# A change to a kernel

A Trainium2 kernel in Tile for eight cores. Each change is traced through the code before it is run; then its result is given, and at the end why.

## The inputs

From the reference program:

~~~python
kernel_name = 'mk_xattn_seq_d2_seqx_r4_21ef65'
~~~

The reference program's inputs, by name, type and shape, before any split over the cores:

~~~text
x: bfloat16 [4, 512, 320]
ctx_2048: bfloat16 [4, 1024, 512]
fside_S_0: bfloat16 [512]
L0_xattn_W_q: bfloat16 [320, 320]
L0_xattn_W_k: bfloat16 [512, 320]
L0_xattn_W_v: bfloat16 [512, 320]
L0_xattn_W_k_ip: bfloat16 [512, 320]
L0_xattn_W_v_ip: bfloat16 [512, 320]
L0_xattn_W_out: bfloat16 [320, 320]
L0_xattn_b_out: bfloat16 [320]
L1_xattn_Wq: bfloat16 [320, 320]
L1_xattn_Wk: bfloat16 [320, 512]
L1_xattn_Wv: bfloat16 [320, 512]
L1_xattn_Wk_ip: bfloat16 [320, 512]
L1_xattn_Wv_ip: bfloat16 [320, 512]
L1_xattn_Wo: bfloat16 [320, 320]
L1_xattn_bo: bfloat16 [320]
~~~

## The kernel

This version passes the check below. Lines that stand in the diff are not repeated here, as marked.

~~~python
import numpy as np
import ml_dtypes
import concourse.bass as bass
from concourse import mybir
ACT = mybir.ActivationFunctionType
ALU = mybir.AluOpType
# ... lines 7 to 258 stand in the diff
            nc.gpsimd.memset(onesf[:], 1.0)
            pn = mm_ps([128, NIP])
            for k in range(4):
                mmul(pn[:], onesf[:], sq[:, k, :], start=(k == 0), stop=(k == 3))
            n2 = wp.tile([128, NIP], F32, name="n2")
# ... lines 264 to 452 stand in the diff
~~~

## The check

Each version is built for the chip and then run in the instruction-level simulator with its race detector on. The run must end, and the outputs must be finite and agree with the reference within bounds. A version can fail by a data race, a semaphore race, a deadlock, NaN or inf, wrong values, a read of memory that it has not written, or a refusal by the build. The simulator fills memory that was never written with NaN and refuses most reads of bytes that still belong to an earlier tile. Tile gives a tile its slot at its first write; tiles of one tag take their slots in the order in which the code first writes them, while other ready work may be reordered; a deadlock over slots is found when the kernel is built.

## Change 1, to the kernel above

~~~diff
--- before.py
+++ after.py
@@ -7,252 +7,267 @@
 AX = mybir.AxisListType
 BF = mybir.dt.bfloat16
 F32 = mybir.dt.float32
-H, D, C, E, T, NQ = 20, 16, 320, 512, 1024, 256
+H, C, CH, E, T, NQ = 10, 320, 160, 512, 1024, 512
 NIP, TXT1 = 4, 77
+NT = 4
 GROUP = [list(range(8))]
-KT = [(0, 128), (128, 128), (256, 64)]
+KT = [(0, 112), (112, 112), (224, 96)]
+AB = ("core_a", "core_b")
 def input_shard_spec():
     return {
-        "x": (("core_a", "core_b"), "hbm", None),
-        "ctx_2048": (("core_a", "core_b"), None, None),
-        "fside_S_0": ("hbm",),
+        "x": (AB, None, None),
+        "ctx_2048": (AB, None, None),
+        "L0_xattn_W_q": (None, "hbm"),
+        "L0_xattn_W_k": (None, "hbm"),
+        "L0_xattn_W_v": (None, "hbm"),
+        "L0_xattn_W_k_ip": (None, "hbm"),
+        "L0_xattn_W_v_ip": (None, "hbm"),
+        "L0_xattn_W_out": ("hbm", None),
+        "L1_xattn_Wq": ("hbm", None),
+        "L1_xattn_Wk": ("hbm", None),
+        "L1_xattn_Wv": ("hbm", None),
+        "L1_xattn_Wk_ip": ("hbm", None),
+        "L1_xattn_Wv_ip": ("hbm", None),
+        "L1_xattn_Wo": (None, "hbm"),
     }
 def _consts():
     p = np.arange(128)
     ident = np.eye(128)
     par = np.stack([(p // 16) % 2 == 0, (p // 16) % 2 == 1], 1)
-    bdm = np.zeros((128, 3, H))
-    for j in range(3):
-        for r in range(128):
-            h = (j * 128 + r) // 16
-            if h < H:
-                bdm[r, j, h] = 1
-    bdv = np.zeros((128, C))
+    bd = np.zeros((128, 2, H))
+    for r in range(128):
+        if r < 32:
+            bd[r, 0, r // 16] = 1
+        bd[r, 1, 2 + r // 16] = 1
+    bdv = np.zeros((128, CH))
     for h in range(H):
         bdv[h * 4:h * 4 + 4, h * 16:h * 16 + 16] = 1
     rows = np.stack([p < 124, p < TXT1, p >= TXT1], 1)
-    return np.concatenate(
-        [ident, par, bdm.reshape(128, 60), bdv, rows], 1
-    ).astype(np.float32)
+    return np.concatenate([ident, par, bd.reshape(128, 2 * H), bdv, rows], 1).astype(ml_dtypes.bfloat16)
 def kernel(tc, ins, outs):
     nc = tc.nc
     out = outs[0]
     x = ins["x"][0]
     ctx = ins["ctx_2048"][0]
-    msk = ins["fside_S_0"]
     cst_np = _consts()
     NCST = cst_np.shape[1]
     cst_d = nc.inline_tensor(cst_np, "cst_tab")
+    mmul = nc.tensor.matmul
+    pid = nc.vector.partition_id()
+    pslot = nc.vector.snap((pid // 2) * 2, min_val=0, max_val=6)
     with (
         tc.sbuf_pool(name="const", bufs=1) as cp,
         tc.sbuf_pool(name="work", bufs=2) as wp,
-        tc.sbuf_pool(name="pp", bufs=3) as ppool,
+        tc.sbuf_pool(name="pp", bufs=2) as ppool,
         tc.psum_pool(name="ps", bufs=2) as ps,
     ):
-        xn = cp.tile([128, 2, C], BF, name="xn")
+        def load_w(name, src, eng, pad=96):
+            t = cp.tile([128, 4, pad + CH], BF, name=name)
+            eng.dma_start(out=t[:, :, pad:pad + CH], in_=src.rearrange("(k p) c -> p k c", p=128))
+            return t
+        def load_c(name, src, eng, pad):
+            n = src.shape[1]
+            t = cp.tile([112, 3, pad + n], BF, name=name)
+            eng.dma_start(out=t[:, 0:2, pad:], in_=src[0:224, :].rearrange("(k p) c -> p k c", p=112))
+            eng.dma_start(out=t[0:96, 2, pad:], in_=src[224:320, :])
+            return t
+        def load_80(name, src, eng):
+            t = cp.tile([80, 2, src.shape[1]], BF, name=name)
+            eng.dma_start(out=t[:], in_=src.rearrange("(k p) c -> p k c", p=80))
+            return t
+        cst = cp.tile([128, NCST], BF, name="cst")
+        nc.scalar.dma_start(out=cst[:], in_=cst_d[:, :])
+        xn = cp.tile([128, NT, C], BF, name="xn")
         nc.scalar.dma_start(out=xn[:], in_=x.rearrange("(t p) c -> p t c", p=128))
-        cst = cp.tile([128, NCST], F32, name="cst")
-        nc.scalar.dma_start(out=cst[:], in_=cst_d[:, :])
         ET = cp.tile([128, 4, T], BF, name="ET")
         for i in range(4):
             nc.sync.dma_start_transpose(
                 out=ET[:, :, i * 256:(i + 1) * 256], in_=ctx[i * 256:(i + 1) * 256, :])
-        def load_w(name, src, eng):
-            t = cp.tile([128, 4, C], BF, name=name)
-            eng.dma_start(out=t[:], in_=src.rearrange("(k p) c -> p k c", p=128))
-            return t
-        def load_c(name, src, eng):
-            t = cp.tile([128, 3, C], BF, name=name)
-            eng.dma_start(out=t[:, 0:2, :], in_=src[0:256, :].rearrange("(k p) c -> p k c", p=128))
-            eng.dma_start(out=t[0:64, 2, :], in_=src[256:320, :])
-            return t
+        wq0 = load_c("wq0", ins["L0_xattn_W_q"], nc.scalar, 96)
         wk0 = load_w("wk0", ins["L0_xattn_W_k"], nc.scalar)
-        wq0 = load_c("wq0", ins["L0_xattn_W_q"], nc.scalar)
-        wv0 = load_w("wv0", ins["L0_xattn_W_v"], nc.scalar)
+        wv0 = cp.tile([128, 4, CH + NIP], BF, name="wv0")
+        nc.scalar.dma_start(out=wv0[:, :, 0:CH], in_=ins["L0_xattn_W_v"].rearrange("(k p) c -> p k c", p=128))
         EN = cp.tile([128, 8, E], BF, name="EN")
         nc.gpsimd.memset(EN[96:128, 7, :], 0.0)
-        nc.scalar.dma_start(out=EN[:, 0:7, :], in_=ctx[0:896, :].rearrange("(c p) e -> p c e", p=128))
+        nc.scalar.dma_start(out=EN[:, 0:4, :], in_=ctx[0:512, :].rearrange("(c p) e -> p c e", p=128))
+        nc.scalar.dma_start(out=EN[:, 4:7, :], in_=ctx[512:896, :].rearrange("(c p) e -> p c e", p=128))
         nc.scalar.dma_start(out=EN[0:124, 7, :], in_=ctx[896:1020, :])
-        wki0 = load_w("wki0", ins["L0_xattn_W_k_ip"], nc.gpsimd)
-        wvi0 = load_w("wvi0", ins["L0_xattn_W_v_ip"], nc.gpsimd)
-        wo0 = load_c("wo0", ins["L0_xattn_W_out"], nc.gpsimd)
+        wk1 = cp.tile([128, 4, 256], BF, name="wk1")
+        wk1i = cp.tile([128, 4, 256], BF, name="wk1i")
+        wv1 = cp.tile([128, 4, 2, CH], BF, name="wv1")
+        nc.sync.dma_start_transpose(out=wk1[:, :, 96:256], in_=ins["L1_xattn_Wk"][:, :])
+        nc.sync.dma_start_transpose(out=wk1i[:, :, 96:256], in_=ins["L1_xattn_Wk_ip"][:, :])
+        nc.sync.dma_start_transpose(out=wv1[:, :, 0, :], in_=ins["L1_xattn_Wv"][:, :])
+        nc.sync.dma_start_transpose(out=wv1[:, :, 1, :], in_=ins["L1_xattn_Wv_ip"][:, :])
+        wki0 = load_w("wki0", ins["L0_xattn_W_k_ip"], nc.sync)
+        wvi0 = load_w("wvi0", ins["L0_xattn_W_v_ip"], nc.sync, 0)
+        wo0 = load_80("wo0", ins["L0_xattn_W_out"], nc.sync)
+        wq1n = load_80("wq1n", ins["L1_xattn_Wq"], nc.sync)
+        wo1n = load_c("wo1n", ins["L1_xattn_Wo"], nc.sync, 0)
         b0 = cp.tile([128, C], BF, name="b0")
-        nc.gpsimd.dma_start(out=b0[:], in_=ins["L0_xattn_b_out"][:].partition_broadcast(128))
+        nc.sync.dma_start(out=b0[:], in_=ins["L0_xattn_b_out"][:].partition_broadcast(128))
         b1 = cp.tile([128, C], BF, name="b1")
-        nc.gpsimd.dma_start(out=b1[:], in_=ins["L1_xattn_bo"][:].partition_broadcast(128))
-        mk = cp.tile([128, 2], BF, name="mk")
-        nc.gpsimd.dma_start(out=mk[:], in_=msk[:].rearrange("(t p) -> p t", p=128))
-        w1 = {}
-        for nm in ("Wk", "Wk_ip", "Wv", "Wv_ip"):
-            t = cp.tile([128, 4, C], BF, name="t" + nm)
-            nc.sync.dma_start_transpose(out=t[:], in_=ins["L1_xattn_" + nm][:, :])
-            w1[nm] = t
-        wq1n = load_c("wq1n", ins["L1_xattn_Wq"], nc.gpsimd)
-        wo1n = load_c("wo1n", ins["L1_xattn_Wo"], nc.gpsimd)
-        identb = cp.tile([128, 128], BF, name="identb")
-        nc.vector.tensor_copy(identb[:], cst[:, 0:128])
-        par = cst[:, 128:130]
-        bdm = cst[:, 130:190].rearrange("p (j h) -> p j h", j=3)
-        bdv = cst[:, 190:510]
-        rm124, rmt, rmi = cst[:, 510:511], cst[:, 511:512], cst[:, 512:513]
+        nc.sync.dma_start(out=b1[:], in_=ins["L1_xattn_bo"][:].partition_broadcast(128))
+        mk = cp.tile([128, NT], BF, name="mk")
+        nc.sync.dma_start(out=mk[:], in_=ins["fside_S_0"][:].rearrange("(t p) -> p t", p=128))
+        identb = cst[:, 0:128]
+        bd = cst[:, 130:150].rearrange("p (j h) -> p j h", j=2)
+        bdv = cst[:, 150:310]
+        msk = cp.tile([128, 5], F32, name="msk")
+        nc.vector.tensor_copy(msk[:, 0:2], cst[:, 128:130])
+        nc.vector.tensor_copy(msk[:, 2:5], cst[:, 310:313])
+        rm124, rmt, rmi = msk[:, 2:3], msk[:, 3:4], msk[:, 4:5]
+        halfc = cp.tile([128, H], F32, name="halfc")
+        nc.gpsimd.memset(halfc[:], -0.5)
+        warm = cp.tile([128, 1], F32, name="warm")
+        nc.scalar.activation(warm[:], halfc[:, 0:1], ACT.Exp)
         def mm_ps(shape, dt=F32):
-            return ps.tile(shape, dt, name="mm", tag="mm")
-        def s_ps(shape):
-            return ps.tile(shape, F32, name="s", tag="s")
+            return ps.tile(shape, dt, name="mm", tag="mm", bufs=2)
+        def s_ps():
+            return ps.tile([128, 2, 2, 128], F32, name="s", tag="s", bufs=4)
         def x_ps(shape):
-            return ps.tile(shape, F32, name="xx", tag="xx")
-        mmul = nc.tensor.matmul
-        def transpose_w(name, src):
-            dst = cp.tile([128, 3, C], BF, name=name)
-            for j, (o, n) in enumerate(KT):
-                pt = mm_ps([128, C], BF)
-                for i, (oi, m) in enumerate(KT):
-                    nc.tensor.transpose(pt[0:n, oi:oi + m], src[0:m, i, o:o + n], identb[0:m, 0:m])
-                nc.vector.tensor_copy(dst[0:n, j, :], pt[0:n, :])
-            return dst
-        xT = cp.tile([128, 3, NQ], BF, name="xT")
-        for j, (o, n) in enumerate(KT):
-            pt = mm_ps([128, NQ], BF)
-            for t in range(2):
-                nc.tensor.transpose(pt[0:n, t * 128:t * 128 + 128], xn[:, t, o:o + n], identb[:])
-            nc.vector.tensor_copy(xT[0:n, j, :], pt[0:n, :])
-        xb = cp.tile([128, 2, C], F32, name="xb")
-        for t in range(2):
-            nc.gpsimd.tensor_tensor(xb[:, t, :], xn[:, t, :], b0[:], ALU.add)
-        qT0 = cp.tile([128, 3, NQ], BF, name="qT0")
-        qbd0 = cp.tile([128, 3, 2, NQ], BF, name="qbd0")
-        for j, (o, n) in enumerate(KT):
-            pq = mm_ps([128, NQ])
-            for k, (ok, m) in enumerate(KT):
-                mmul(pq[0:n, :], wq0[0:m, k, o:o + n], xT[0:m, k, :], start=(k == 0), stop=(k == 2))
-            nc.vector.tensor_copy(qT0[0:n, j, :], pq[0:n, :])
-            for a in range(2):
-                nc.vector.tensor_scalar(qbd0[0:n, j, a, :], pq[0:n, :], par[0:n, a:a + 1], None, ALU.mult)
-        K0T = cp.tile([128, 3, T], BF, name="K0T")
-        K1T = cp.tile([128, 3, T], BF, name="K1T")
+            return ps.tile(shape, F32, name="xx", tag="xx", bufs=2)
         ev = [0]
         def evac(o_, i_):
             ev[0] += 1
-            if ev[0] % 2:
-                nc.scalar.copy(o_, i_)
-            else:
-                nc.vector.tensor_copy(o_, i_)
-        def vevac(o_, i_):
-            nc.vector.tensor_copy(o_, i_)
-        def kproj0(j, half, ev_=evac):
-            o, n = KT[j]
+            (nc.scalar.copy if ev[0] % 2 else nc.vector.tensor_copy)(o_, i_)
+        def rep(t, eng=nc.vector):
+            n = t.shape[1]
+            p = t.shape[0]
+            eng.tensor_copy(t[:, :, 0:96].rearrange("p k (r c) -> p k r c", r=3),
+                            t[:, :, 96:128].unsqueeze(2).broadcast_to([p, n, 3, 32]))
+        rep(wq0)
+        rep(wk0)
+        xT = cp.tile([112, 3, NQ], BF, name="xT")
+        for j, (o, n) in enumerate(KT):
+            pt = mm_ps([128, NQ], BF)
+            for t in range(NT):
+                nc.tensor.transpose(pt[0:n, t * 128:t * 128 + 128], xn[:, t, o:o + n], identb)
+            evac(xT[0:n, j, :], pt[0:n, :])
+        qbd0 = cp.tile([128, 2, 2, NQ], BF, name="qbd0")
+        for j in range(2):
+            pq = mm_ps([128, NQ])
+            for k, (ok, m) in enumerate(KT):
+                mmul(pq[:], wq0[0:m, k, j * 128:j * 128 + 128], xT[0:m, k, :], start=(k == 0), stop=(k == 2))
+            nc.vector.tensor_scalar(qbd0[:, j, 0, :], pq[:], msk[:, 0:1], None, ALU.mult)
+            nc.scalar.activation(qbd0[:, j, 1, :], pq[:], ACT.Copy, scale=msk[:, 1:2])
+        K0T = cp.tile([128, 2, T], BF, name="K0T")
+        K1T = cp.tile([128, 2, T], BF, name="K1T")
+        def kproj0(j, half):
             pk = mm_ps([128, 512])
             for k in range(4):
-                mmul(pk[0:n, :], wk0[:, k, o:o + n], ET[:, k, half * 512:half * 512 + 512],
+                mmul(pk[:], wk0[:, k, j * 128:j * 128 + 128], ET[:, k, half * 512:half * 512 + 512],
                      start=(k == 0), stop=(k == 3))
-            ev_(K0T[0:n, j, half * 512:half * 512 + 512], pk[0:n, :])
+            evac(K0T[:, j, half * 512:half * 512 + 512], pk[:])
         def kproj1(j, half):
-            o, n = KT[j]
             pk = mm_ps([128, 512])
             st = 0
+            js = slice(j * 128, j * 128 + 128)
             if half == 0:
                 for k in range(4):
-                    mmul(pk[0:n, 0:TXT1], w1["Wk"][:, k, o:o + n], ET[:, k, 0:TXT1], start=(k == 0), stop=(k == 3))
+                    mmul(pk[:, 0:TXT1], wk1[:, k, js], ET[:, k, 0:TXT1], start=(k == 0), stop=(k == 3))
                 st = TXT1
             for k in range(4):
-                mmul(pk[0:n, st:512], w1["Wk_ip"][:, k, o:o + n], ET[:, k, half * 512 + st:half * 512 + 512],
+                mmul(pk[:, st:512], wk1i[:, k, js], ET[:, k, half * 512 + st:half * 512 + 512],
                      start=(k == 0), stop=(k == 3))
-            vevac(K1T[0:n, j, half * 512:half * 512 + 512], pk[0:n, :])
+            evac(K1T[:, j, half * 512:half * 512 + 512], pk[:])
         ipT = cp.tile([128, 4, NIP], BF, name="ipT")
-        nc.vector.tensor_copy(ipT[:], ET[:, :, 1020:1024])
         ET7 = cp.tile([128, 4, 128], BF, name="ET7")
-        nc.vector.tensor_copy(ET7[:, :, 0:124], ET[:, :, 896:1020])
-        nc.vector.memset(ET7[:, :, 124:128], 0.0)
         VX = cp.tile([128, 8, H, 21], BF, name="VX")
-        nc.gpsimd.memset(VX[:, :, :, 20:21], 1.0)
-        nc.gpsimd.tensor_scalar(VX[:, 7, :, 20:21], VX[:, 7, :, 20:21], rm124, None, ALU.mult)
         V1 = cp.tile([128, 8, H, 17], BF, name="V1")
         V1c = cp.tile([128, H, 2, 17], BF, name="V1c")
-        nc.gpsimd.memset(V1[:, :, :, 16:17], 1.0)
-        nc.gpsimd.memset(V1c[:, :, :, 16:17], 1.0)
-        nc.gpsimd.tensor_scalar(V1c[:, :, 0, 16:17], V1c[:, :, 0, 16:17], rmt, None, ALU.mult)
-        nc.gpsimd.tensor_scalar(V1c[:, :, 1, 16:17], V1c[:, :, 1, 16:17], rmi, None, ALU.mult)
-        def vproj0(c, ev_=evac):
-            pv = mm_ps([128, C + NIP])
+        def vprep():
+            nc.vector.tensor_copy(wv0[:, :, CH:CH + NIP], ET[:, :, 1020:1024])
+            nc.vector.tensor_copy(ipT[:], ET[:, :, 1020:1024])
+            nc.vector.tensor_copy(ET7[:, :, 0:124], ET[:, :, 896:1020])
+            nc.vector.memset(ET7[:, :, 124:128], 0.0)
+            nc.gpsimd.memset(VX[:, :, :, 20:21], 1.0)
+            nc.gpsimd.tensor_scalar(VX[:, 7, :, 20:21], VX[:, 7, :, 20:21], rm124, None, ALU.mult)
+            nc.gpsimd.memset(V1[:, :, :, 16:17], 1.0)
+            nc.gpsimd.memset(V1c[:, :, :, 16:17], 1.0)
+            nc.gpsimd.tensor_scalar(V1c[:, :, 0, 16:17], V1c[:, :, 0, 16:17], rmt, None, ALU.mult)
+            nc.gpsimd.tensor_scalar(V1c[:, :, 1, 16:17], V1c[:, :, 1, 16:17], rmi, None, ALU.mult)
+        def vproj0(c):
+            pv = mm_ps([128, CH + NIP])
             for k in range(4):
                 lt = ET7[:, k, :] if c == 7 else ET[:, k, c * 128:c * 128 + 128]
-                mmul(pv[:, 0:C], lt, wv0[:, k, :], start=(k == 0), stop=(k == 3))
-            for k in range(4):
-                lt = ET7[:, k, :] if c == 7 else ET[:, k, c * 128:c * 128 + 128]
-                mmul(pv[:, C:C + NIP], lt, ipT[:, k, :], start=(k == 0), stop=(k == 3))
-            ev_(VX[:, c, :, 0:16], pv[:, 0:C].rearrange("p (h d) -> p h d", h=H))
-            nc.vector.tensor_copy(VX[:, c, :, 16:20], pv[:, C:C + NIP].unsqueeze(1).broadcast_to([128, H, NIP]))
+                mmul(pv[:], lt, wv0[:, k, :], start=(k == 0), stop=(k == 3))
+            evac(VX[:, c, :, 0:16], pv[:, 0:CH].rearrange("p (h d) -> p h d", h=H))
+            nc.vector.tensor_copy(VX[:, c, :, 16:20], pv[:, CH:CH + NIP].unsqueeze(1).broadcast_to([128, H, NIP]))
         def vproj1(c):
-            pv = mm_ps([128, C])
-            for k in range(4):
-                mmul(pv[:], ET[:, k, c * 128:c * 128 + 128], w1["Wv_ip"][:, k, :], start=(k == 0), stop=(k == 3))
-            pvr = pv[:].rearrange("p (h d) -> p h d", h=H)
             if c == 0:
-                nc.vector.tensor_scalar(V1c[:, :, 1, 0:16], pvr, rmi, None, ALU.mult)
-                pv2 = mm_ps([128, C])
+                pv = mm_ps([128, 2, CH])
                 for k in range(4):
-                    mmul(pv2[:], ET[:, k, 0:128], w1["Wv"][:, k, :], start=(k == 0), stop=(k == 3))
-                nc.vector.tensor_scalar(V1c[:, :, 0, 0:16], pv2[:].rearrange("p (h d) -> p h d", h=H), rmt, None, ALU.mult)
+                    mmul(pv[:], ET[:, k, 0:128], wv1[:, k], start=(k == 0), stop=(k == 3))
+                for i, m in enumerate((rmt, rmi)):
+                    nc.vector.tensor_scalar(V1c[:, :, i, 0:16], pv[:, i].rearrange("p (h d) -> p h d", h=H), m, None, ALU.mult)
             else:
-                vevac(V1[:, c, :, 0:16], pvr)
-        for half in range(2):
-            kproj0(0, half)
-        def qk_exp(KTt, qbd, qoff, g):
-            j = g // 2
-            rts = [2 * (g % 2), 2 * (g % 2) + 1]
-            P = ppool.tile([128, 4, 2, 2, 2, 128], BF, name="P", tag="P")
-            for cpair in range(4):
-                s = s_ps([128, 2, 2, 2, 128])
-                for c in range(2):
-                    for r, rt in enumerate(rts):
-                        ch = cpair * 2 + c
-                        mmul(s[:, r, c, :, :],
-                             KTt[32 * rt:32 * rt + 32, j, ch * 128:ch * 128 + 128],
-                             qbd[32 * rt:32 * rt + 32, j, :, qoff:qoff + 128],
-                             start=True, stop=True)
-                nc.scalar.activation(P[:, cpair], s[:], ACT.Exp, scale=0.25)
-                yield None
-            yield P
-        def pv0_head(P, h, XX, st):
-            r, a = (h % 4) // 2, h % 2
+                pv = mm_ps([128, CH])
+                for k in range(4):
+                    mmul(pv[:], ET[:, k, c * 128:c * 128 + 128], wv1[:, k, 1, :], start=(k == 0), stop=(k == 3))
+                evac(V1[:, c, :, 0:16], pv[:].rearrange("p (h d) -> p h d", h=H))
+        def p_tiles(lay):
+            return [ppool.tile([128, 8, 2, 128], BF, name=f"P{lay}_{r}", tag=f"P{lay}_{r}") for r in range(5)]
+        def qk_block(KTt, qbd, qo, blk, Ps):
+            ss = [s_ps() for _ in range(4)]
+            j = 0 if blk == 0 else 1
+            for c in range(2):
+                for r in range(4):
+                    ch = 2 * r + c if blk == 0 else 2 * (blk - 1) + c
+                    mmul(ss[r][:, c], KTt[32 * r:32 * r + 32, j, ch * 128:ch * 128 + 128],
+                         qbd[32 * r:32 * r + 32, j, :, qo:qo + 128], start=True, stop=True)
+            for r in range(4):
+                dst = Ps[0][:, 2 * r:2 * r + 2] if blk == 0 else Ps[1 + r][:, 2 * blk - 2:2 * blk]
+                nc.scalar.activation(dst, ss[r][:], ACT.Exp, scale=0.25)
+        def pslice(Ps, h, ch):
+            return Ps[h // 2][:, ch, h % 2, :]
+        def pv0_head(Ps, h, XX, hx, st):
             u = mm_ps([128, 512])
             for ch in range(8):
-                lt = P[:, ch // 2, r, ch % 2, a, :]
+                lt = pslice(Ps, h, ch)
                 mmul(u[:], lt, EN[:, ch, :], start=(ch == 0), stop=(ch == 7))
-                mmul(XX[:, h, :], lt, VX[:, ch, h, :], start=(ch == 0), stop=(ch == 7), skip_group_check=True)
+                mmul(XX[:, hx, :], lt, VX[:, ch, h, :], start=(ch == 0), stop=(ch == 7), skip_group_check=True)
             nc.vector.bn_stats(st[:, h, :], u[:])
-        def pv1_head(P, h, O1):
-            r, a = (h % 4) // 2, h % 2
-            hh = h % 10
-            for ch in range(8):
-                lt = P[:, ch // 2, r, ch % 2, a, :]
-                if ch == 0:
-                    mmul(O1[:, hh, :, :], lt, V1c[:, h, :, :], start=True, stop=False, skip_group_check=True)
-                else:
-                    mmul(O1[:, hh, 1, :], lt, V1[:, ch, h, :], start=False, stop=(ch == 7), skip_group_check=True)
-        kibd = cp.tile([128, 3, H, NIP], BF, name="kibd")
-        vibd = cp.tile([80, C], BF, name="vibd")
+        def pv1(Ps, h, ch, O1, start, stop):
+            lt = pslice(Ps, h, ch)
+            if ch == 0:
+                mmul(O1[:, h, :, :], lt, V1c[:, h, :, :], start=start, stop=stop, skip_group_check=True)
+            else:
+                mmul(O1[:, h, 1, :], lt, V1[:, ch, h, :], start=start, stop=stop, skip_group_check=True)
+        kibd = cp.tile([128, 2, H, NIP], BF, name="kibd")
+        vibd = cp.tile([128, CH], BF, name="vibd")
         invn = cp.tile([128, NIP], F32, name="invn")
-        halfc = cp.tile([128, H], F32, name="halfc")
-        nc.gpsimd.memset(halfc[:], -0.5)
-        ones_b = cp.tile([128, 128], BF, name="ones_b")
-        nc.gpsimd.memset(ones_b[:], 1.0)
-        def ip_prep():
-            for j, (o, n) in enumerate(KT):
+        pipz = [cp.tile([128, 128], BF, name=f"pipz{t}") for t in range(NT)]
+        wq1 = cp.tile([112, 3, 256], BF, name="wq1")
+        wo1 = cp.tile([80, 2, C], BF, name="wo1")
+        xb = cp.tile([128, NT, C], F32, name="xb")
+        wkr = {}
+        def ip_prep0():
+            nc.gpsimd.memset(wki0[:, :, 0:96], 0.0)
+            for t in range(NT):
+                nc.gpsimd.memset(pipz[t][:], 0.0)
+            for t in range(NT):
+                nc.gpsimd.tensor_tensor(xb[:, t, :], xn[:, t, :], b0[:], ALU.add)
+        def ip_prep1():
+            for j in range(2):
                 pk = mm_ps([128, NIP])
                 for k in range(4):
-                    mmul(pk[0:n, :], wki0[:, k, o:o + n], ipT[:, k, :], start=(k == 0), stop=(k == 3))
-                kt = wp.tile([128, NIP], F32, name="kt")
-                nc.vector.tensor_copy(kt[0:n, :], pk[0:n, :])
+                    lt = wki0[:, k, 96:224] if j == 0 else wki0[:, k, 128:256]
+                    mmul(pk[:], lt, ipT[:, k, :], start=(k == 0), stop=(k == 3))
+                kt = wp.tile([128, NIP], BF, name="kt")
+                nc.vector.tensor_copy(kt[:], pk[:])
                 nc.vector.tensor_tensor(
-                    kibd[0:n, j], kt[0:n, :].unsqueeze(1).broadcast_to([n, H, NIP]),
-                    bdm[0:n, j, :].unsqueeze(2).broadcast_to([n, H, NIP]), ALU.mult)
-            iprep = wp.tile([128, 4, H, NIP], BF, name="iprep")
-            nc.vector.tensor_copy(iprep[:], ipT[:].unsqueeze(2).broadcast_to([128, 4, H, NIP]))
-            pv = mm_ps([80, C])
+                    kibd[:, j], kt[:].unsqueeze(1).broadcast_to([128, H, NIP]),
+                    bd[:, j, :].unsqueeze(2).broadcast_to([128, H, NIP]), ALU.mult)
+        def ip_prep2():
+            iprep = wp.tile([128, 4, 128], BF, name="iprep")
+            nc.vector.memset(iprep[:], 0.0)
+            nc.vector.tensor_copy(iprep[:, :, 0:40].rearrange("p k (h n) -> p k h n", h=H),
+                                  ipT[:].unsqueeze(2).broadcast_to([128, 4, H, NIP]))
+            pv = mm_ps([128, CH])
             for k in range(4):
-                mmul(pv[:], iprep[:, k].rearrange("p h n -> p (h n)"), wvi0[:, k, :], start=(k == 0), stop=(k == 3))
-            nc.vector.tensor_tensor(vibd[:], pv[:], bdv[0:80, :], ALU.mult)
+                mmul(pv[:], iprep[:, k], wvi0[:, k, :], start=(k == 0), stop=(k == 3))
+            nc.vector.tensor_tensor(vibd[:], pv[:], bdv, ALU.mult)
             sq = wp.tile([128, 4, NIP], F32, name="sq")
             nc.vector.tensor_tensor(sq[:], ipT[:], ipT[:], ALU.mult)
             onesf = wp.tile([128, 128], F32, name="onesf")
@@ -264,189 +279,212 @@
             nc.vector.tensor_scalar(n2[:], pn[:], 1e-24, None, ALU.max)
             nc.gpsimd.tensor_tensor(invn[:], n2[:], halfc[:, 0:NIP], ALU.pow)
             nc.vector.tensor_scalar(invn[:], invn[:], 0.5, None, ALU.mult)
-        x1s = []
-        qbd1s = []
-        def att_to_T(att, extra):
-            pt = mm_ps([128, 3, 128])
+        def w_prep_q():
             for j, (o, n) in enumerate(KT):
-                mmul(pt[0:n, j, :], att[:, o:o + n], identb[:], start=True, stop=(extra is None), skip_group_check=True)
-                if extra is not None:
-                    mmul(pt[0:n, j, :], extra[0][:, o:o + n], extra[1][:], start=False, stop=True, skip_group_check=True)
-            aT = wp.tile([128, 3, 128], BF, name="aT")
-            vevac(aT[:, 0:2, :], pt[:, 0:2, :])
-            vevac(aT[0:64, 2, :], pt[0:64, 2, :])
+                pt = mm_ps([128, CH], BF)
+                for i in range(2):
+                    nc.tensor.transpose(pt[0:n, i * 80:i * 80 + 80], wq1n[:, i, o:o + n], identb[0:80, 0:80])
+                nc.vector.tensor_copy(wq1[0:n, j, 96:256], pt[0:n, :])
+            rep(wq1)
+        def w_prep_o():
+            for i in range(2):
+                pt = mm_ps([128, C], BF)
+                for j, (o, n) in enumerate(KT):
+                    nc.tensor.transpose(pt[0:80, o:o + n], wo1n[0:n, j, i * 80:i * 80 + 80], identb[0:n, 0:n])
+                nc.vector.tensor_copy(wo1[:, i, :], pt[0:80, :])
+        x1s, qbd1s = {}, {}
+        def att_to_T(att, pipT):
+            pt = mm_ps([80, 2, 128])
+            for i in range(2):
+                mmul(pt[:, i, :], att[:, i * 80:i * 80 + 80], identb, start=True, stop=(pipT is None), skip_group_check=True)
+                if pipT is not None:
+                    mmul(pt[:, i, :], vibd[:, i * 80:i * 80 + 80], pipT[:], start=False, stop=True, skip_group_check=True)
+            aT = wp.tile([80, 2, 128], BF, name="aT")
+            nc.vector.tensor_copy(aT[:], pt[:])
             return aT
-        def finish0(t, XX, st):
+        def ip_scores(t):
             qo = t * 128
-            X = wp.tile([128, H, 21], F32, name="X")
-            nc.vector.tensor_copy(X[:], XX[:])
-            rz = wp.tile([128, H], F32, name="rz")
-            nc.vector.reciprocal(rz[:], X[:, :, 20])
-            att = wp.tile([128, C], BF, name="att")
-            nc.vector.tensor_tensor(att[:].rearrange("p (h d) -> p h d", h=H), X[:, :, 0:16],
-                                    rz[:].unsqueeze(2).broadcast_to([128, H, 16]), ALU.mult)
-            m2 = wp.tile([128, H, 2], F32, name="m2")
-            mean = st[:].rearrange("p h (a b) -> p h a b", a=2)[:, :, :, 1]
-            cv = st[:].rearrange("p h (a b) -> p h a b", a=2)[:, :, :, 2]
-            nc.vector.tensor_tensor(m2[:], mean, mean, ALU.mult)
-            nc.vector.scalar_tensor_tensor(m2[:], m2[:], 256.0, cv, ALU.mult, ALU.add)
-            n2 = wp.tile([128, H], F32, name="nu2")
+            pp_ = mm_ps([128, H, NIP])
+            n = 0
+            for j in range(2):
+                for a in range(2):
+                    mmul(pp_[:], qbd0[:, j, a, qo:qo + 128], kibd[:, j], start=(n == 0), stop=(n == 3))
+                    n += 1
+            sc = wp.tile([128, H, NIP], F32, name="ipsc")
+            nc.vector.tensor_scalar(sc[:], pp_[:], 0.25, None, ALU.mult)
+            return sc
+        def ip_piece(t, XX, st, sc, att, h0, h1):
+            n = h1 - h0
+            rz = wp.tile([128, n], F32, name=f"rz{h0}")
+            nc.vector.reciprocal(rz[:], XX[:, :, 20])
+            nc.vector.tensor_tensor(att[:, h0 * 16:h1 * 16].rearrange("p (h d) -> p h d", h=n), XX[:, :, 0:16],
+                                    rz[:].unsqueeze(2).broadcast_to([128, n, 16]), ALU.mult)
+            m2 = wp.tile([128, n, 2], F32, name=f"m2{h0}")
+            sv = st[:, h0:h1, :].rearrange("p h (a b) -> p h a b", a=2)
+            nc.vector.tensor_tensor(m2[:], sv[:, :, :, 1], sv[:, :, :, 1], ALU.mult)
+            nc.vector.scalar_tensor_tensor(m2[:], m2[:], 256.0, sv[:, :, :, 2], ALU.mult, ALU.add)
+            n2 = wp.tile([128, n], F32, name=f"nu2{h0}")
             nc.vector.tensor_tensor(n2[:], m2[:, :, 0], m2[:, :, 1], ALU.add)
             nc.vector.tensor_tensor(n2[:], n2[:], rz[:], ALU.mult)
             nc.vector.tensor_tensor(n2[:], n2[:], rz[:], ALU.mult)
             nc.vector.tensor_scalar(n2[:], n2[:], 1e-24, None, ALU.max)
-            rn = wp.tile([128, H], F32, name="rn")
-            nc.gpsimd.tensor_tensor(rn[:], n2[:], halfc[:], ALU.pow)
-            nc.vector.tensor_tensor(rn[:], rn[:], rz[:], ALU.mult)
-            pip_ps = mm_ps([128, H, NIP])
-            for j, (o, n) in enumerate(KT):
-                mmul(pip_ps[:], qT0[0:n, j, qo:qo + 128], kibd[0:n, j], start=(j == 0), stop=(j == 2))
-            f = wp.tile([128, H, NIP], F32, name="f")
-            nc.vector.tensor_tensor(f[:], X[:, :, 16:20], rn[:].unsqueeze(2).broadcast_to([128, H, NIP]), ALU.mult)
-            nc.vector.tensor_tensor(f[:], f[:], invn[:].unsqueeze(1).broadcast_to([128, H, NIP]), ALU.mult)
-            nc.vector.scalar_tensor_tensor(f[:], pip_ps[:], 0.25, f[:], ALU.mult, ALU.add)
-            mx = wp.tile([128, H], F32, name="mx")
+            rn = wp.tile([128, n], F32, name=f"rn{h0}")
+            nc.gpsimd.tensor_tensor(rn[:], n2[:], halfc[:, 0:n], ALU.pow)
+            f = wp.tile([128, n, NIP], F32, name=f"f{h0}")
+            nc.vector.tensor_tensor(f[:], XX[:, :, 16:20], rz[:].unsqueeze(2).broadcast_to([128, n, NIP]), ALU.mult)
+            nc.vector.tensor_tensor(f[:], f[:], invn[:].unsqueeze(1).broadcast_to([128, n, NIP]), ALU.mult)
+            nc.vector.tensor_tensor(f[:], f[:], rn[:].unsqueeze(2).broadcast_to([128, n, NIP]), ALU.mult)
+            nc.vector.tensor_tensor(f[:], f[:], sc[:, h0:h1, :], ALU.add)
+            mx = wp.tile([128, n], F32, name=f"mx{h0}")
             nc.vector.reduce_max(mx[:], f[:], axis=AX.X)
-            nc.vector.tensor_tensor(f[:], f[:], mx[:].unsqueeze(2).broadcast_to([128, H, NIP]), ALU.subtract)
+            nc.vector.tensor_tensor(f[:], f[:], mx[:].unsqueeze(2).broadcast_to([128, n, NIP]), ALU.subtract)
             nc.scalar.activation(f[:], f[:], ACT.Exp)
-            sm = wp.tile([128, H], F32, name="sm")
+            sm = wp.tile([128, n], F32, name=f"sm{h0}")
             nc.vector.reduce_sum(sm[:], f[:], axis=AX.X)
             nc.vector.reciprocal(sm[:], sm[:])
             nc.vector.tensor_scalar(sm[:], sm[:], mk[:, t:t + 1], None, ALU.mult)
-            pip = wp.tile([128, H, NIP], BF, name="pip")
-            nc.vector.tensor_tensor(pip[:], f[:], sm[:].unsqueeze(2).broadcast_to([128, H, NIP]), ALU.mult)
-            ptp = mm_ps([80, 128], BF)
-            nc.tensor.transpose(ptp[:], pip[:].rearrange("p h n -> p (h n)"), identb[:])
-            pipT = wp.tile([80, 128], BF, name="pipT")
-            vevac(pipT[:], ptp[:])
-            aT = att_to_T(att, (vibd, pipT))
+            nc.vector.tensor_tensor(pipz[t][:, h0 * 4:h1 * 4].rearrange("p (h n) -> p h n", h=n), f[:],
+                                    sm[:].unsqueeze(2).broadcast_to([128, n, NIP]), ALU.mult)
+        def finish0(t, att):
+            ptp = mm_ps([128, 128], BF)
+            nc.tensor.transpose(ptp[:], pipz[t][:], identb)
+            pipT = wp.tile([128, 128], BF, name="pipT")
+            nc.vector.tensor_copy(pipT[:], ptp[:])
+            aT = att_to_T(att, pipT)
             po = mm_ps([128, C])
-            for j, (o, n) in enumerate(KT):
-                mmul(po[:], aT[0:n, j, :], wo0[0:n, j, :], start=(j == 0), stop=(j == 2))
-            x1 = wp.tile([128, C], F32, name="x1")
-            nc.vector.tensor_tensor(x1[:], po[:], xb[:, t, :], ALU.add)
+            for i in range(2):
+                mmul(po[:], aT[:, i, :], wo0[:, i, :], start=(i == 0), stop=(i == 1))
+            pb = wp.tile([128, C], BF, name="pb")
+            nc.vector.tensor_copy(pb[:], po[:])
+            xch = wp.tile([128, 8, C], BF, name="xch")
+            with tc.collective(replica_groups=GROUP, shared_outs=[xch[:]], sems=1) as cc:
+                (recv,) = cc.sems
+                inc = cc.remote_dma_broadcast_einops(xch[:], pb[:], remote_sem=recv, repeat="R p f -> S p R f")
+                cc.wait_inc(recv, inc, acquire=[xch[:]])
+            x1 = wp.tile([128, C], F32, name="x1", bufs=3)
+            mine = xch[:, bass.ds(pslot, 2), :]
+            nc.vector.tensor_tensor(x1[:], mine[:, 0, :], xb[:, t, :], ALU.add)
+            nc.vector.tensor_tensor(x1[:], mine[:, 1, :], x1[:], ALU.add)
             x1b = wp.tile([128, C], BF, name="x1b")
             nc.vector.tensor_copy(x1b[:], x1[:])
-            nc.gpsimd.tensor_tensor(x1[:], x1[:], b1[:], ALU.add)
             ptx = mm_ps([128, 3, 128], BF)
             for j, (o, n) in enumerate(KT):
-                nc.tensor.transpose(ptx[0:n, j, :], x1b[:, o:o + n], identb[:])
-            x1T = wp.tile([128, 3, 128], BF, name="x1T")
-            vevac(x1T[:, 0:2, :], ptx[:, 0:2, :])
-            vevac(x1T[0:64, 2, :], ptx[0:64, 2, :])
-            qbd1 = wp.tile([128, 3, 2, 128], BF, name="qbd1")
-            pq = mm_ps([128, 3, 128])
-            for j, (o, n) in enumerate(KT):
+                nc.tensor.transpose(ptx[0:n, j, :], x1b[:, o:o + n], identb)
+            x1T = wp.tile([112, 3, 128], BF, name="x1T")
+            nc.vector.tensor_copy(x1T[:, 0:2, :], ptx[0:112, 0:2, :])
+            nc.vector.tensor_copy(x1T[0:96, 2, :], ptx[0:96, 2, :])
+            qbd1 = wp.tile([128, 2, 2, 128], BF, name="qbd1")
+            pq = mm_ps([128, 2, 128])
+            for j in range(2):
                 for k, (ok, m) in enumerate(KT):
-                    mmul(pq[0:n, j, :], wq1[0:m, k, o:o + n], x1T[0:m, k, :], start=(k == 0), stop=(k == 2))
+                    mmul(pq[:, j, :], wq1[0:m, k, j * 128:j * 128 + 128], x1T[0:m, k, :], start=(k == 0), stop=(k == 2))
             for a in range(2):
-                nc.vector.tensor_scalar(qbd1[:, 0:2, a, :], pq[:, 0:2, :], par[:, a:a + 1], None, ALU.mult)
-                nc.vector.tensor_scalar(qbd1[0:64, 2, a, :], pq[0:64, 2, :], par[0:64, a:a + 1], None, ALU.mult)
-            x1s.append(x1)
-            qbd1s.append(qbd1)
-        atts1 = {}
-        def norm1(t, O1, half):
-            if half == 0:
-                atts1[t] = wp.tile([128, C], BF, name="att1")
-            att = atts1[t]
-            rz = wp.tile([128, 10, 2], F32, name="rz1")
+                nc.vector.tensor_scalar(qbd1[:, :, a, :], pq[:], msk[:, a:a + 1], None, ALU.mult)
+            nc.gpsimd.tensor_tensor(x1[:], x1[:], b1[:], ALU.add)
+            x1s[t] = x1
+            qbd1s[t] = qbd1
+        every = cp.tile([128, NT, 8, C], BF, name="every")
+        def finish1(t, O1):
+            rz = wp.tile([128, H, 2], F32, name="rz1")
             nc.vector.reciprocal(rz[:], O1[:, :, :, 16])
-            o = wp.tile([128, 10, 2, 16], F32, name="o1")
-            nc.vector.tensor_tensor(o[:], O1[:, :, :, 0:16], rz[:].unsqueeze(3).broadcast_to([128, 10, 2, 16]), ALU.mult)
-            nc.vector.tensor_tensor(att[:, half * 160:half * 160 + 160].rearrange("p (h d) -> p h d", h=10),
-                                    o[:, :, 0, :], o[:, :, 1, :], ALU.add)
-        every = cp.tile([128, 2, 8, C], BF, name="every")
-        def finish1(t):
-            aT = att_to_T(atts1[t], None)
+            o = wp.tile([128, H, 2, 16], F32, name="o1")
+            nc.vector.tensor_tensor(o[:], O1[:, :, :, 0:16], rz[:].unsqueeze(3).broadcast_to([128, H, 2, 16]), ALU.mult)
+            att = wp.tile([128, CH], BF, name="att1")
+            nc.vector.tensor_tensor(att[:].rearrange("p (h d) -> p h d", h=H), o[:, :, 0, :], o[:, :, 1, :], ALU.add)
+            aT = att_to_T(att, None)
             po = mm_ps([128, C])
-            for j, (o, n) in enumerate(KT):
-                mmul(po[:], aT[0:n, j, :], wo1[0:n, j, :], start=(j == 0), stop=(j == 2))
+            for i in range(2):
+                mmul(po[:], aT[:, i, :], wo1[:, i, :], start=(i == 0), stop=(i == 1))
             ob = wp.tile([128, C], BF, name="ob")
-            nc.vector.tensor_tensor(ob[:], po[:], x1s[t][:], ALU.add)
+            nc.vector.scalar_tensor_tensor(ob[:], x1s[t][:], 0.5, po[:], ALU.mult, ALU.add)
             with tc.collective(replica_groups=GROUP, shared_outs=[every[:, t]], sems=1) as cc:
                 (recv,) = cc.sems
                 inc = cc.remote_dma_broadcast_einops(every[:, t], ob[:], remote_sem=recv, repeat="R p f -> S p R f")
                 cc.wait_inc(recv, inc, acquire=[every[:, t]])
-            nc.sync.dma_start(
-                out=out.rearrange("b (h t p) c -> t p (b h) c", h=2, t=2)[t], in_=every[:, t])
-        def layer0(t):
-            XX = x_ps([128, H, 21])
-            st = wp.tile([128, H, 6], F32, name="st")
-            gens = [qk_exp(K0T, qbd0, t * 128, g) for g in range(5)]
-            cur = None
-            for v in gens[0]:
-                yield
-                cur = v
-            for g in range(5):
-                nxt = iter(gens[g + 1]) if g < 4 else None
-                npv = None
-                for i in range(4):
-                    if nxt is not None:
-                        npv = next(nxt)
-                    pv0_head(cur, g * 4 + i, XX, st)
-                    yield
-                if nxt is not None:
-                    cur = next(nxt)
-            finish0(t, XX, st)
-            yield
-        def layer1(t):
-            O1 = None
-            gens = [qk_exp(K1T, qbd1s[t], 0, g) for g in range(5)]
-            cur = None
-            for v in gens[0]:
-                yield
-                cur = v
-            for g in range(5):
-                nxt = iter(gens[g + 1]) if g < 4 else None
-                for i in range(4):
-                    h = g * 4 + i
-                    if h % 10 == 0:
-                        O1 = x_ps([128, 10, 2, 17])
-                    if nxt is not None:
-                        next(nxt)
-                    pv1_head(cur, h, O1)
-                    if h % 10 == 9:
-                        norm1(t, O1, h // 10)
-                    yield
-                if nxt is not None:
-                    cur = next(nxt)
-            finish1(t)
-            yield
-        def drain(g):
-            for _ in g:
-                pass
-        fill = []
+            fin = wp.tile([128, 4, C], BF, name="fin")
+            ev4 = every[:, t].rearrange("p (b h) c -> p b h c", h=2)
+            if t < NT - 1:
+                nc.gpsimd.tensor_tensor(fin[:], ev4[:, :, 0, :], ev4[:, :, 1, :], ALU.add)
+            else:
+                nc.vector.tensor_tensor(fin[:], ev4[:, :, 0, :], ev4[:, :, 1, :], ALU.add)
+            nc.sync.dma_start(out=out.rearrange("b (t p) c -> t p b c", t=NT)[t], in_=fin[:])
+        P0 = {0: p_tiles(0)}
+        P1 = {}
+        kproj0(0, 0)
+        kproj0(0, 1)
+        qk_block(K0T, qbd0, 0, 0, P0[0])
+        kproj0(1, 0)
+        qk_block(K0T, qbd0, 0, 1, P0[0])
+        vprep()
+        kproj0(1, 1)
         for c in range(8):
             vproj0(c)
-        for j in (1, 2):
-            for half in range(2):
-                fill.append(lambda j=j, half=half: kproj0(j, half, vevac))
-        fill.append(ip_prep)
-        wq1 = None
-        wtr = {}
-        fill.append(lambda: wtr.__setitem__("q", transpose_w("wq1", wq1n)))
-        fill.append(lambda: wtr.__setitem__("o", transpose_w("wo1", wo1n)))
-        for j in range(3):
-            for half in range(2):
-                fill.append(lambda j=j, half=half: kproj1(j, half))
-        for c in range(8):
-            fill.append(lambda c=c: vproj1(c))
-        gA = layer0(0)
-        n = 0
-        for _ in gA:
-            n += 1
-            if fill and n > 1:
-                fill.pop(0)()
-            if len(fill) and "q" in wtr:
-                wq1 = wtr["q"]
-            if "o" in wtr:
-                wo1 = wtr["o"]
-        for f in fill:
-            f()
-        gB = layer0(1)
-        g1 = layer1(0)
-        for i, _ in enumerate(gB):
-            if i >= 5:
-                next(g1, None)
-        drain(g1)
-        drain(layer1(1))
+            if c in (1, 3, 5):
+                qk_block(K0T, qbd0, 0, 2 + c // 2, P0[0])
+        ip_prep0()
+        rep(wk1, nc.gpsimd)
+        rep(wk1i, nc.gpsimd)
+        fills = {
+            2: [ip_prep1], 3: [ip_prep2], 4: [w_prep_q, w_prep_o],
+            5: [lambda: kproj1(0, 0), lambda: kproj1(0, 1)],
+            6: [lambda: kproj1(1, 0), lambda: kproj1(1, 1)],
+            7: [lambda: vproj1(0), lambda: vproj1(1), lambda: vproj1(2)],
+            8: [lambda: vproj1(3), lambda: vproj1(4), lambda: vproj1(5)],
+            9: [lambda: vproj1(6), lambda: vproj1(7)],
+        }
+        def l1_pv_all(t):
+            O1 = x_ps([128, H, 2, 17])
+            for h in range(H):
+                for ch in range(8):
+                    pv1(P1[t], h, ch, O1, ch == 0, ch == 7)
+            finish1(t, O1)
+        for t in range(NT):
+            st = wp.tile([128, H, 6], F32, name="st")
+            att = wp.tile([128, CH], BF, name="att")
+            if t + 1 < NT:
+                P0[t + 1] = p_tiles(0)
+            XX = None
+            for i in range(H):
+                if i < 4 or i == 9:
+                    if t + 1 < NT:
+                        qk_block(K0T, qbd0, (t + 1) * 128, i if i < 4 else 4, P0[t + 1])
+                elif 1 <= t < NT - 1:
+                    if i == 4:
+                        P1[t - 1] = p_tiles(1)
+                    qk_block(K1T, qbd1s[t - 1], 0, i - 4, P1[t - 1])
+                if i == 0:
+                    XX, h0 = x_ps([128, 6, 21]), 0
+                if i == 6:
+                    XX, h0 = x_ps([128, 4, 21]), 6
+                pv0_head(P0[t], i, XX, i - h0, st)
+                if t == 0:
+                    for f in fills.get(i, []):
+                        f()
+                if i == 4:
+                    sc = ip_scores(t)
+                if i == 5:
+                    ip_piece(t, XX, st, sc, att, 0, 6)
+                if i == 9:
+                    ip_piece(t, XX, st, sc, att, 6, 10)
+                if i == 2 and t >= 2:
+                    l1_pv_all(t - 2)
+            finish0(t, att)
+        t = NT - 2
+        P1[t] = p_tiles(1)
+        for blk in range(5):
+            qk_block(K1T, qbd1s[t], 0, blk, P1[t])
+        l1_pv_all(t)
+        t = NT - 1
+        P1[t] = p_tiles(1)
+        O1 = x_ps([128, H, 2, 17])
+        for blk in range(5):
+            qk_block(K1T, qbd1s[t], 0, blk, P1[t])
+            if blk == 0:
+                for h in range(2):
+                    for ch in range(8):
+                        pv1(P1[t], h, ch, O1, h == 0 and ch == 0, False)
+            else:
+                for h in range(2, H):
+                    for ch in (2 * blk - 2, 2 * blk - 1):
+                        pv1(P1[t], h, ch, O1, False, blk == 4 and h == H - 1 and ch == 7)
+        finish1(t, O1)
~~~

### Trace

1. Hunks in order.
 - Constants: H=10, CH=160, NQ=512, NT=4, KT=(112,112,96). The input spec now splits heads over "hbm" and batches over AB.
 - `_consts`: bf16 table of 128+2+20+160+3 = 313 columns.
 - Loads: padded weight tiles, `load_80`, `wv0` with 4 extra columns, transposes into `wk1`, `wk1i`, `wv1`.
 - `rep` copies columns 96:128 three times into 0:96.
 - PSUM tags: mm 2, s 4, xx 2. P tiles: ten tags, two slots each.
 - New `xch` all-core exchange and `pslot`; `x1` has bufs=3; `every` grows; new `fin`; the driver is rewritten.

2. Spec and constants. x per core is [512,320], so `(t p)` gives t=4; the mask is now the whole 512. cst slices 0:128, 128:130, 130:150, 150:310 and 310:313 match the concatenation. W_q gives [320,160], Wq [160,320], Wo [320,160]; each loader's rows fit (224+96, or 2×80).

3. PSUM space. `s` is 2·2·128 fp32 = 2 KiB, one bank; u is 512 fp32; O1 is 340 fp32. Slots: 2+4+2 = 8 banks, exactly full.

4. SBUF space in bytes per partition, rounded to 32.
 - const: cst 640, xn 2560, ET 8192, wq0 1536, wk0 2048, wv0 1312, EN 8192, wk1 and wk1i 4096, wv1 2560, wki0 2048, wvi0, wo0 and wq1n 3840, wo1n 960, b0 and b1 1280, mk, msk, halfc and warm 160. Subtotal 39424.
 - xT 3072, qbd0, K0T and K1T 12288, ipT 32, ET7 1024, VX 3360, V1 2720, V1c 704, kibd 160, vibd 320, invn 32, pipz 1024, wq1 1536, wo1 1280, xb 5120, every 20480. Total 92576.
 - work: one set of two-slot tiles is 16832 (xch 5120, fin 2560, o1 1280, iprep 1024, qbd1 1024, the rest small), so 33664; x1 3·1280 = 3840. Total 37504.
 - P: 10·2·4096 = 81920.
 - Sum 212000 against about 208 KiB (about 212,800). It fits by about 800 bytes; the Trainium skill's SBUF page gives 208 KiB as an approximate figure, so some risk stays.

5. `rep(wq0)`: who writes what it reads? `load_c` writes `t[:, 0:2, pad:]` on 112 partitions and `t[0:96, 2, pad:]`. `rep` uses p=112 and n=3, so it reads `t[96:112, 2, 96:128]`, which no line writes. Those NaN bytes go to `t[96:112, 2, 0:96]`. Consumers: `mmul(pq[:], wq0[0:m, k, ...])` with m=96 at k=2, so rows 96:112 never reach the array. `rep(wq1)` does the same, since `wq1[0:n, j, 96:256]` has n=96 at j=2, and the product again uses `wq1[0:m, ...]`. Both tiles lie in a one-slot pool, with no earlier tile under them. The NaN stays in dead bytes; it fails only if a NaN copy alone is refused. This remains the main doubt.

6. Other rep calls: wk0, wk1 and wk1i have 128 full partitions in columns 96:256. Destination 0:96 and source 96:128 do not overlap. The transposes write `[:, :, 96:256]`: byte offset 192, a multiple of 32; 160 source rows, a multiple of 16; all on nc.sync.

7. QK indexing. j=0 columns are four copies of heads 0 and 1; j=1 is heads 2..9. Block 0: row tile r computes chunks 2r and 2r+1 into `Ps[0][:, 2r:2r+2]`. Block 1: chunks 0,1 into `Ps[1+r]`; block 4: chunks 6,7. Head 9: `Ps[4][:, ch, 1]`, parity 1 in rows 112:128 of row tile 3. Each row tile has its own bank, so no two row tiles share one. The second start in a bank clears bits only; c=0 is already complete.

8. Layer 0 masking. `ET7[:, :, 124:128]` is 0, `EN[96:128, 7]` is cleared before the DMA of 124 rows, and the ones column is scaled by rm124. Chunk 7's last rows thus add nothing. `wv0[:, :, 160:164]` is written by `vprep` before vproj0.

9. IP path. kibd j=0 uses wki0 columns 96:224, masked by bd to rows 0:32, hence heads 0,1 once; j=1 uses 128:256. Summing qbd0 over a restores q. iprep is zeroed before its 40 columns, pipz by memset, so vibd and pipT rows beyond 40 are zero. Each VectorE instruction with XX, po or pv has one PSUM tensor input.

10. Fill order at t=0: i=2 makes kibd, i=3 invn and vibd, i=4 wq1 and wo1 and then `ip_scores`, i=5 `ip_piece`. Each writer precedes its reader. kproj1 and vproj1 finish by i=9, before layer 1 blocks at t=1.

11. Slots.
 - xx at t=2: XX_a, O1(0), XX_b; XX_b needs one of the two slots free, and XX_a is freed by `ip_piece` at i=5. No cycle.
 - x1: t=0,1,2 fill three slots; finish0(3) needs x1[0], whose last read is `l1_pv_all(0)` at t=2.
 - qbd1: finish0(2) needs qbd1[0], read at t=1; finish0(3) needs qbd1[1], read at t=2.
 - P0[t+1] replaces P0[t-1], already consumed; P1 likewise.

12. Last tile's O1: only h=0, ch=0 has start. The Trainium skill's PSUM page says first_mm clears the whole bank on the written quadrants, here all four. Heads 1..9 find clear bits at ch=0, overwrite, and add for ch≥1. In blk 1, heads 2..9 take ch 0 and 1; blk 4 takes 6 and 7. All ten heads are complete before `finish1`.

13. Exchange. `xch[:, ds(pslot,2)]` with pslot = 2·(pid//2) selects the pair, matching the `(b h)` order of the old output. Each core has the whole x1; `ob` takes 0.5·x1 plus its own head part, and `fin` adds the two. b0 and b1 count once. Slot reuse at t=2: could peers overwrite unread bytes? `shared_outs=[xch[:]]` declares the buffer and Tile's collective has ready signals that its peers wait for; `acquire` orders the reads. The internals of that call are unseen.

14. att_to_T: i=0 start and add, then i=1 start and add, so i=0 is complete when its bits clear. Output is 80 partitions from 0, and wo0 and wo1 have 80 rows. Legal.

15. Weighing: no index, order or slot fault found. The riskiest access is `rep` on rows 96:112 of k=2, closed for values by `wq0[0:m, k, ...]` and `wq1[0:m, k, ...]`; a strict unwritten-read check would refuse it. Next is the SBUF margin of about 800 bytes. The forecast is a pass, with a read of unwritten memory as the leading alternative.

Verdict before the run: it passes the check (chance of passing: 64 in 100).

### Result

The version read memory that it had not written, or went out of bounds.

~~~text
concourse.bass_interp.WorkerFailure: Worker process crashed during simulation: 1 (exit code 1), 2 (exit code 1), 3 (exit code 1), 4 (exit code 1), 5 (exit code 1), 6 (exit code 1), 7 (exit code 1), 8 (exit code 1)
Worker 1 raised RuntimeError: Attempt to read data for sbuf tensor wq0_117 (id: 9) accessed memory that's partially uninitialized
(The other workers' errors are in this exception's `raised`, and on stderr.)
~~~

## Trying a fix

Step 5 found this fault: the tensor `wq0_117` in the message is the tile `wq0`, and the refused read is the copy in `rep(wq0)` over rows 96:112 of k=2. `rep(wq1)` has the same slip, so both tiles need written bytes there before the copy.

~~~diff
--- before.py
+++ after.py
@@ -137,4 +137,5 @@
             eng.tensor_copy(t[:, :, 0:96].rearrange("p k (r c) -> p k r c", r=3),
                             t[:, :, 96:128].unsqueeze(2).broadcast_to([p, n, 3, 32]))
+        nc.vector.memset(wq0[96:112, 2, 96:128], 0.0)
         rep(wq0)
         rep(wk0)
@@ -286,4 +287,5 @@
                     nc.tensor.transpose(pt[0:n, i * 80:i * 80 + 80], wq1n[:, i, o:o + n], identb[0:80, 0:80])
                 nc.vector.tensor_copy(wq1[0:n, j, 96:256], pt[0:n, :])
+            nc.vector.memset(wq1[96:112, 2, 96:128], 0.0)
             rep(wq1)
         def w_prep_o():
~~~

Each memset fills exactly the 16 rows by 32 columns that the copy read unwritten, and touches no byte of a load or of `wq1[0:n, j, 96:256]`. The products still stop at row 96, so values stay the same, and no tile is added to SBUF. The remaining risk is a second fault that the early stop hid, most likely in the `xch` exchange or the summed output; a pass is more likely. Chance of passing: 79 in 100.

The patched version passed the check.

The run confirms that with these bytes written the whole kernel passes; it was not run on a chip. The patch removes the refused read: the copy in `rep(wq0)`, and by the code the one in `rep(wq1)`, now reads only written bytes. It serves the check alone: no product reads the bytes that it fills or their copies, so the outputs do not depend on them. It gives up no part of the change and costs two small VectorE memsets. Another place to mend is `rep`, by copying only rows 0:96 of block 2 for `wq0` and `wq1`; `wk0`, `wk1` and `wk1i` need all 128 rows in every block. The hunk for `wq1` was not run alone, so its need rests on the code.

## Why change 1 failed

The deciding rule is in the stated check: a copy that reads memory not written fails, whether or not its value is used. Before the change, block 2 of `load_c` also had unwritten rows, below `t[0:64, 2, :]`, but no line copied the whole tile, and the products and transposes shown read only `[0:m, k, ...]`, `[0:m, i, ...]` or `[0:n, j, ...]`.

A chip would not be harmed by these lines, by the code (not run): the copy puts stale bytes of a partition into unused bytes of the same partition, the Trainium skill's VectorE page says lanes have no cross-lane path, and both products stop at row 96.

The trace in hindsight. Step 5 went wrong in its verdict. It found the unwritten rows, then wrote "The NaN stays in dead bytes; it fails only if a NaN copy alone is refused" and left that open. The check had already settled it by listing "a read of memory that it has not written" as a failure of its own, apart from NaN and wrong values. What the consumers read decides only the numbers. Step 15 repeated the error by calling the access "closed for values" and forecasting a pass, with refusal attributed to a "strict" check.

Step 5's facts, including the twin in `rep(wq1)`, are right. Step 4's doubt about the SBUF margin has no bearing: the const subtotals of 39424 and 92576 recount correctly, the failing version got through the build to simulation, and the patched version adds no tile and passes. The other steps do not bear on the message, and the pass showed no further fault behind it.

To carry over. When a change adds or widens a read of a tile, such as a whole-tile copy, or changes what is written to the tile, compare the bytes read with the bytes written before it; a shorter last block is one place where they differ. Under this check the copy itself must read written bytes, even where every later product skips those rows.
